# A change to a kernel

A Trainium2 kernel in raw Bass. Each change is traced through the code before it is run; then its result is given, and at the end why.

## The inputs

From the reference program:

~~~python
kernel_name = 'mk_xattn_seq_d2_seqx_r4_2575f5'
~~~

The reference program's inputs, by name, type and shape:

~~~text
x: float32 [16, 256, 512]
ctx_2048: float32 [16, 256, 512]
L0_xattn_theta_w: float32 [128, 256]
L0_xattn_theta_b: float32 [128]
L0_xattn_phi_w: float32 [128, 256]
L0_xattn_phi_b: float32 [128]
L0_xattn_g_w: float32 [128, 256]
L0_xattn_g_b: float32 [128]
L0_xattn_w_w: float32 [256, 128]
L0_xattn_w_b: float32 [256]
L0_xattn_bn_gamma: float32 [256]
L0_xattn_bn_beta: float32 [256]
L0_xattn_bn_mean: float32 [256]
L0_xattn_bn_var: float32 [256]
L1_xattn_Wq: float32 [32, 256]
L1_xattn_bq: float32 [32]
L1_xattn_Wk: float32 [32, 256]
L1_xattn_bk: float32 [32]
L1_xattn_Wv: float32 [256, 256]
L1_xattn_bv: float32 [256]
~~~

## The kernel

This version passes the check below.

~~~python
from collections import namedtuple
from contextlib import ExitStack
import concourse.bass as bass
from concourse import mybir
P = 128
F32 = mybir.dt.float32
F32R = mybir.dt.float32r
ALU = mybir.AluOpType
ACT = mybir.ActivationFunctionType
AX_X = mybir.AxisListType.X
EPS = 1e-5
WARM_UP, KEEP_WARM = 13, 14
COL_THETA_B, COL_BQ, COL_BK, COL_BV, COL_WB, COL_GAMMA, COL_BETA, COL_MEAN, COL_VAR = 0, 1, 2, 3, 5, 7, 9, 11, 13
COLS = 15
class Batch(namedtuple("Batch", "pair parity")):
    def number(self):
        return self.pair * 2 + self.parity
    def plus(self, n):
        both = self.parity + n
        return Batch(self.pair + both // 2, both % 2)
def count(batch, per_batch, done):
    return batch.number() * per_batch + done
def xattn_kernel(nc, x, ctx, vectors, w_pgv, w_pack_a, w_pack_b, CI, D, out):
    B, C, N = x.shape
    A_COLS, B_COLS = w_pack_a.shape[1], w_pack_b.shape[1]
    CK, NT, REP = C // P, N // P, P // D
    PG = 2 * CI
    assert CI == P and N == 512 and PG + C == 512 and REP == NT and B % 2 == 0
    x_rows = x.rearrange("b (k p) n -> b p k n", p=P)
    ctx_rows = ctx.rearrange("b (k p) n -> b p k n", p=P)
    out_rows = out.rearrange("b (k p) n -> b k p n", p=P)
    with ExitStack() as stack:
        def sb(name, shape, dt=F32):
            return stack.enter_context(nc.sbuf_tensor(name, shape, dt))
        def ps(name):
            return stack.enter_context(nc.psum_tensor(name, [P, 512], F32))
        def sem(name):
            return stack.enter_context(nc.semaphore(name))
        s_ps = [ps(f"s_ps{j}") for j in range(NT)]
        pv_ps = [ps(f"pv_ps{c}") for c in range(CK)]
        ring_ps = [ps(f"ring_ps{r}") for r in range(2)]
        k_ps = pv_ps[0]
        q_ps, q_st_ps = s_ps[2], s_ps[3]
        RING = ["pgv0", "pgv1", "pgv2", "pgv3", "theta", "mt", "t1", "wy0", "wy1"]
        def bank(batch, item):
            return ring_ps[(batch.parity * len(RING) + RING.index(item)) % 2]
        def pt_bank(i, last_batch):
            return [ring_ps[0], ring_ps[1], s_ps[0], s_ps[1]][i] if last_batch else s_ps[i]
        vec = sb("vec", [P, COLS])
        pack_a = sb("pack_a", [P, A_COLS])
        pack_b = sb("pack_b", [P, B_COLS])
        def views(pack, widths):
            ends = [sum(widths[:n + 1]) for n in range(len(widths))]
            return [pack[:, end - width:end] for end, width in zip(ends, widths)]
        wk, bpg, ident = views(pack_a, (CK * P, PG, P))
        wtheta_raw, ww_raw, wq = views(pack_b, (CK * CI, CK * CI, CK * D))
        wk_raw, wq, wtheta_raw, ww_raw = (w.rearrange("p (k n) -> p k n", k=CK) for w in (wk, wq, wtheta_raw, ww_raw))
        pgv_raw = sb("pgv_raw", [P, CK, 512])
        pgv_wh = sb("pgv_wh", [P, CK, 512], F32R)
        pgv_wl = sb("pgv_wl", [P, CK, 512], F32R)
        wk_h = sb("wk_h", [P, CK, P], F32R)
        wk_l = sb("wk_l", [P, CK, P], F32R)
        wtheta_h = sb("wtheta_h", [P, CK, CI], F32R)
        wtheta_l = sb("wtheta_l", [P, CK, CI], F32R)
        ww_scaled = sb("ww_scaled", [P, CK, CI])
        ww = sb("ww", [P, C])
        stack_sel = {part: sb(f"sel_{part}", [P, NT, REP, D], F32R) for part in "hl"}
        STACK_GROUPS = {"h": (0, 2), "l": (1, 3)}
        K_LOW = slice(2 * D, 4 * D)
        bn = sb("bn", [P, 8, CK])
        bn_shift = sb("bn_shift", [P, CK])
        warm = sb("warm", [P, N], mybir.dt.bfloat16)
        exp_warm = sb("exp_warm", [P, CK])
        x_sb = [sb(f"x_sb{p}", [P, CK, N]) for p in range(2)]
        ctx_sb = [sb(f"ctx_sb{p}", [P, CK, N]) for p in range(2)]
        ctx_h = [sb(f"ctx_h{p}", [P, CK, N], F32R) for p in range(2)]
        ctx_l = [sb(f"ctx_l{p}", [P, CK, N], F32R) for p in range(2)]
        x_h = sb("x_h", [P, CK, N], F32R)
        x_l = sb("x_l", [P, CK, N], F32R)
        phig = sb("phig", [P, NT, PG])
        theta_h = sb("theta_h", [P, N], F32R)
        theta_l = sb("theta_l", [P, N], F32R)
        mt = sb("mt", [P, CI])
        t1_h = sb("t1_h", [P, C], F32R)
        t1_l = sb("t1_l", [P, C], F32R)
        x1 = [sb(f"x1_{p}", [P, CK, N]) for p in range(2)]
        v_h = [sb(f"v_h{p}", [P, NT, C], F32R) for p in range(2)]
        v_l = [sb(f"v_l{p}", [P, NT, C], F32R) for p in range(2)]
        q_h, q_l = sb("q_h", [P, P], F32R), sb("q_l", [P, P], F32R)
        k_st = [sb(f"k_st{p}", [P, N], F32R) for p in range(2)]
        q_st = sb("q_st", [P, N], F32R)
        negmax = sb("negmax", [P, NT])
        rowsum = sb("rowsum", [P, NT])
        rowinv = sb("rowinv", [P, NT])
        probs = sb("probs", [P, NT, N])
        pt_h = sb("pt_h", [P, NT, N], F32R)
        pt_l = sb("pt_l", [P, NT, N], F32R)
        out_sb = [sb(f"out_sb{p}", [P, CK, N]) for p in range(2)]
        vec_loaded, pack_a_loaded, pack_b_loaded = sem("vec_loaded"), sem("pack_a_loaded"), sem("pack_b_loaded")
        pgv_loaded = sem("pgv_loaded")
        ctx_loaded = [sem(f"ctx_loaded{p}") for p in range(2)]
        x_loaded = [sem(f"x_loaded{p}") for p in range(2)]
        stored = [sem(f"stored{p}") for p in range(2)]
        bn_steps, std_ready = sem("bn_steps"), sem("std_ready")
        ww_scaled_done, ww_ready, ww_saved = sem("ww_scaled_done"), sem("ww_ready"), sem("ww_saved")
        warm_filled, pgv_wh_done = sem("warm_filled"), sem("pgv_wh_done")
        weights_split, sel_steps = sem("weights_split"), sem("sel_steps")
        SEL_STEPS = len(stack_sel) + REP
        ctx_h_done, ctx_l_done = sem("ctx_h_done"), sem("ctx_l_done")
        x_h_done, x_l_done = sem("x_h_done"), sem("x_l_done")
        k_ready, pgv_ready, theta_ready, mt_ready = sem("k_ready"), sem("pgv_ready"), sem("theta_ready"), sem("mt_ready")
        t1_ready, wy_ready, q_ready = sem("t1_ready"), sem("wy_ready"), sem("q_ready")
        q_st_ready = sem("q_st_ready")
        s_ready, pt_ready, pv_ready = sem("s_ready"), sem("pt_ready"), sem("pv_ready")
        kh_saved, vh_saved, thetah_saved, mt_saved = sem("kh_saved"), sem("vh_saved"), sem("thetah_saved"), sem("mt_saved")
        t1h_saved, qh_saved, exp_done, probs_done_act = sem("t1h_saved"), sem("qh_saved"), sem("exp_done"), sem("probs_done_act")
        q_st_saved = sem("q_st_saved")
        pth_saved = sem("pth_saved")
        pgv_saved, x1_saved, negmax_done, rowinv_done = sem("pgv_saved"), sem("x1_saved"), sem("negmax_done"), sem("rowinv_done")
        ptl_saved, out_saved, probs_done_dve = sem("ptl_saved"), sem("out_saved"), sem("probs_done_dve")
        kl_saved, ql_saved, thetal_saved, t1l_saved = sem("kl_saved"), sem("ql_saved"), sem("thetal_saved"), sem("t1l_saved")
        block = stack.enter_context(nc.Block())
        def run_slots(eng, slot):
            slot(Batch(-1, 1), True, False)
            slot(Batch(0, 0), True, True)
            slot(Batch(0, 1), True, True)
            with eng.Fori(1, B // 2 - 1) as pair:
                slot(Batch(pair, 0), True, True)
                slot(Batch(pair, 1), True, True)
            slot(Batch(B // 2 - 1, 0), True, True)
            slot(Batch(B // 2 - 1, 1), False, True)
        def is_at_least(batch, n):
            return batch.number() >= n if isinstance(batch.pair, int) else True
        def is_at_most(batch, n):
            return batch.number() <= n if isinstance(batch.pair, int) else n >= B - 3
        def is_second(batch):
            return is_at_most(batch, 1) and is_at_least(batch, 1)
        @block.sync
        def _(sp):
            sp.dma_start(ctx_sb[0][:], ctx_rows[0]).then_inc(ctx_loaded[0], 16)
            sp.dma_start(pgv_raw[:], w_pgv.rearrange("(k p) n -> p k n", p=P)).then_inc(pgv_loaded, 16)
            sp.dma_start(pack_a[:], w_pack_a).then_inc(pack_a_loaded, 16)
            sp.dma_start(x_sb[0][:], x_rows[0]).then_inc(x_loaded[0], 16)
            sp.dma_start(pack_b[:], w_pack_b).then_inc(pack_b_loaded, 16)
            sp.dma_start(ctx_sb[1][:], ctx_rows[1]).then_inc(ctx_loaded[1], 16)
            sp.dma_start(x_sb[1][:], x_rows[1]).then_inc(x_loaded[1], 16)
            def slot(b, layer0, layer1):
                if not layer1:
                    return
                n, p = b.number(), b.parity
                if is_at_most(b, B - 3):
                    sp.wait_ge(ctx_h_done, count(b, 1, 1))
                    sp.wait_ge(ctx_l_done, count(b, 1, 1))
                    sp.dma_start(ctx_sb[p][:], ctx_rows[n + 2]).then_inc(ctx_loaded[p], 16)
                    sp.wait_ge(x1_saved, count(b, CK, CK))
                    sp.dma_start(x_sb[p][:], x_rows[n + 2]).then_inc(x_loaded[p], 16)
                for c in range(CK):
                    sp.wait_ge(out_saved, count(b, CK, c + 1))
                    sp.dma_start(out_rows[n, c], out_sb[p][:, c, :]).then_inc(stored[p], 16)
            run_slots(sp, slot)
            for p in range(2):
                sp.wait_ge(stored[p], 16 * CK * (B // 2))
        @block.gpsimd
        def _(pool):
            def split_low(b):
                pool.wait_ge(ctx_h_done, count(b, 1, 1))
                nc.gpsimd.tensor_tensor(ctx_l[b.parity][:], ctx_sb[b.parity][:], ctx_h[b.parity][:].bitcast(F32),
                                        ALU.subtract).then_inc(ctx_l_done, 1)
            def split_x(a):
                pool.wait_ge(x_h_done, count(a, 1, 1))
                nc.gpsimd.tensor_tensor(x_l[:], x_sb[a.parity][:], x_h[:].bitcast(F32), ALU.subtract).then_inc(x_l_done, 1)
            for sel in stack_sel.values():
                nc.gpsimd.memset(sel[:].bitcast(mybir.dt.uint32), 0).then_inc(sel_steps, 1)
            pool.wait_ge(sel_steps, len(stack_sel))
            pool.wait_ge(pack_a_loaded, 16)
            for key, groups in STACK_GROUPS.items():
                for g in groups:
                    nc.gpsimd.tensor_copy(stack_sel[key][:, :, g, :],
                                          ident.rearrange("p (j d) -> p j d", j=NT)).then_inc(sel_steps, 1)
            split_x(Batch(0, 0))
            def slot(b, layer0, layer1):
                if is_at_most(b, B - 3):
                    split_low(b.plus(2))
                    split_x(b.plus(2))
            run_slots(pool, slot)
        @block.scalar
        def _(act):
            act.dma_start(vec[:], vectors).then_inc(vec_loaded, 16)
            act.wait_ge(bn_steps, 1)
            nc.scalar.activation(bn[:, 1, :], bn[:, 0, :], ACT.Sqrt).then_inc(std_ready, 1)
            act.wait_ge(ctx_loaded[0], 16)
            nc.scalar.copy(ctx_h[0][:], ctx_sb[0][:]).then_inc(ctx_h_done, 1)
            act.wait_ge(pgv_loaded, 16)
            nc.scalar.copy(pgv_wh[:], pgv_raw[:]).then_inc(pgv_wh_done, 1)
            def save_k_high(a):
                act.wait_ge(k_ready, count(a, 1, 1))
                nc.scalar.activation(k_st[a.parity][:], k_ps[:], ACT.Identity,
                                     bias=vec[:, COL_BK:COL_BK + 1]).then_inc(kh_saved, 1)
            def save_v_high(a, j):
                act.wait_ge(pgv_ready, count(a, NT, j + 1))
                nc.scalar.copy(v_h[a.parity][:, j, :], bank(a, f"pgv{j}")[:, PG:]).then_inc(vh_saved, 1)
            def exponential(b, j):
                act.wait_ge(negmax_done, count(b, NT, j + 1))
                nc.scalar.activation(probs[:, j, :], s_ps[j][:], ACT.Exp, bias=negmax[:, j:j + 1],
                                     accum_out=rowsum[:, j:j + 1]).then_inc(exp_done, 1)
            def normalise(b, j):
                act.wait_ge(rowinv_done, count(b, 2, 2))
                nc.scalar.activation(probs[:, j, :], probs[:, j, :], ACT.Copy,
                                     scale=rowinv[:, j:j + 1]).then_inc(probs_done_act, 1)
            def save_pt_high(b, last_batch):
                for i in range(NT):
                    act.wait_ge(pt_ready, count(b, NT, i + 1))
                    nc.scalar.copy(pt_h[:, i, :], pt_bank(i, last_batch)[:]).then_inc(pth_saved, 1)
            def save_theta_high(a):
                act.wait_ge(theta_ready, count(a, 1, 1))
                nc.scalar.activation(theta_h[:], bank(a, "theta")[:], ACT.Identity,
                                     bias=vec[:, COL_THETA_B:COL_THETA_B + 1]).then_inc(thetah_saved, 1)
            def save_mt(a):
                act.wait_ge(mt_ready, count(a, 1, 1))
                nc.scalar.copy(mt[:], bank(a, "mt")[:, 0:CI]).then_inc(mt_saved, 1)
            def save_t1_high(a):
                act.wait_ge(t1_ready, count(a, 1, 1))
                nc.scalar.copy(t1_h[:], bank(a, "t1")[:, 0:C]).then_inc(t1h_saved, 1)
            def save_q_high(a):
                act.wait_ge(q_ready, count(a, 1, 1))
                nc.scalar.activation(q_h[:], q_ps[:, 0:P], ACT.Identity,
                                     bias=vec[:, COL_BQ:COL_BQ + 1]).then_inc(qh_saved, 1)
            def save_q_stacked(a):
                act.wait_ge(q_st_ready, count(a, 1, 1))
                nc.scalar.copy(q_st[:], q_st_ps[:]).then_inc(q_st_saved, 1)
            def slot(b, layer0, layer1):
                a = b.plus(1)
                if not layer1:
                    for j in range(NT):
                        save_v_high(a, j)
                    save_theta_high(a)
                    save_mt(a)
                    save_t1_high(a)
                    save_k_high(a)
                    nc.scalar.activation(exp_warm[:], bn[:, 1, :], ACT.Exp)
                    save_q_high(a)
                    save_k_high(a.plus(1))
                    save_v_high(a.plus(1), 0)
                    save_q_stacked(a)
                    save_v_high(a.plus(1), 1)
                elif is_second(a):
                    exponential(b, 0)
                    save_v_high(a, 2)
                    exponential(b, 1)
                    exponential(b, 2)
                    save_v_high(a, 3)
                    exponential(b, 3)
                    normalise(b, 2)
                    normalise(b, 3)
                    save_theta_high(a)
                    save_mt(a)
                    save_pt_high(b, False)
                    save_t1_high(a)
                    save_q_high(a)
                    save_q_stacked(a)
                elif layer0:
                    exponential(b, 0)
                    save_v_high(a, 0)
                    exponential(b, 1)
                    exponential(b, 2)
                    save_v_high(a, 1)
                    exponential(b, 3)
                    normalise(b, 2)
                    normalise(b, 3)
                    save_v_high(a, 2)
                    save_k_high(a)
                    save_v_high(a, 3)
                    save_pt_high(b, False)
                    save_theta_high(a)
                    save_mt(a)
                    save_t1_high(a)
                    save_q_high(a)
                    save_q_stacked(a)
                else:
                    for j in range(NT):
                        exponential(b, j)
                    save_pt_high(b, True)
            run_slots(act, slot)
        @block.vector
        def _(dve):
            def split_high(b):
                dve.wait_ge(ctx_loaded[b.parity], (b.pair + 1) * 16)
                nc.vector.tensor_copy(ctx_h[b.parity][:], ctx_sb[b.parity][:]).then_inc(ctx_h_done, 1)
            def split_x_high(a):
                dve.wait_ge(x_loaded[a.parity], (a.pair + 1) * 16)
                if is_at_least(a, 1):
                    dve.wait_ge(theta_ready, count(a.plus(-1), 1, 1))
                nc.vector.tensor_copy(x_h[:], x_sb[a.parity][:]).then_inc(x_h_done, 1)
            steps = [0]
            var, std, inv, sq, half, scale, diff, prod = (bn[:, k, :] for k in range(8))
            def step(instruction):
                steps[0] += 1
                instruction.then_inc(bn_steps, 1)
                dve.wait_ge(bn_steps, steps[0])
            def col(c):
                return vec[:, c:c + CK]
            def batch_norm():
                dve.wait_ge(std_ready, 1)
                step(nc.vector.reciprocal(inv, std))
                step(nc.vector.tensor_tensor(sq, inv, inv, ALU.mult))
                step(nc.vector.tensor_tensor(half, sq, var, ALU.mult))
                step(nc.vector.tensor_scalar(half, half, -0.5, 1.5, ALU.mult, ALU.add))
                step(nc.vector.tensor_tensor(inv, inv, half, ALU.mult))
                step(nc.vector.tensor_tensor(scale, inv, col(COL_GAMMA), ALU.mult))
                step(nc.vector.tensor_tensor(diff, col(COL_WB), col(COL_MEAN), ALU.subtract))
                step(nc.vector.tensor_tensor(prod, diff, scale, ALU.mult))
                step(nc.vector.tensor_tensor(bn_shift[:], prod, col(COL_BETA), ALU.add))
            def scale_ww():
                dve.wait_ge(pack_b_loaded, 16)
                for c in range(CK):
                    nc.vector.tensor_scalar(ww_scaled[:, c, :], ww_raw[:, c, :], scale[:, c:c + 1], 1.0 / N,
                                            ALU.mult, ALU.mult).then_inc(ww_scaled_done, 1)
            nc.vector.memset(warm[:], 0.0).then_inc(warm_filled, 1)
            dve.wait_ge(vec_loaded, 16)
            step(nc.vector.tensor_scalar(var, col(COL_VAR), EPS, None, ALU.add))
            batch_norm()
            dve.wait_ge(ctx_h_done, 1)
            nc.vector.tensor_tensor(ctx_l[0][:], ctx_sb[0][:], ctx_h[0][:].bitcast(F32), ALU.subtract).then_inc(ctx_l_done, 1)
            dve.wait_ge(pgv_wh_done, 1)
            nc.vector.tensor_tensor(pgv_wl[:], pgv_raw[:], pgv_wh[:].bitcast(F32), ALU.subtract).then_inc(weights_split, 1)
            split_x_high(Batch(0, 0))
            def split_weights(raw, high, low, done):
                dve.wait_ge(pack_b_loaded, 16)
                nc.vector.tensor_copy(high[:], raw).then_inc(weights_split, 1)
                dve.wait_ge(weights_split, done + 1)
                nc.vector.tensor_tensor(low[:], raw, high[:].bitcast(F32), ALU.subtract).then_inc(weights_split, 1)
            def save_ww():
                dve.wait_ge(ww_ready, 1)
                nc.vector.tensor_copy(ww[:], s_ps[1][:, 0:C]).then_inc(ww_saved, 1)
            def row_max(b, j):
                dve.wait_ge(s_ready, count(b, NT, j + 1))
                nc.vector.tensor_reduce(negmax[:, j:j + 1], s_ps[j][:], AX_X, ALU.max, negate=True).then_inc(negmax_done, 1)
            def row_inverse(b, h):
                dve.wait_ge(exp_done, count(b, NT, 2 * h + 2))
                nc.vector.reciprocal(rowinv[:, 2 * h:2 * h + 2], rowsum[:, 2 * h:2 * h + 2]).then_inc(rowinv_done, 1)
            def normalise(b, j):
                dve.wait_ge(rowinv_done, count(b, 2, j // 2 + 1))
                nc.vector.tensor_scalar(probs[:, j, :], probs[:, j, :], rowinv[:, j:j + 1], None,
                                        ALU.mult).then_inc(probs_done_dve, 1)
            def save_pgv(a, j):
                src = bank(a, f"pgv{j}")
                dve.wait_ge(vh_saved, count(a, NT, j + 1))
                nc.vector.tensor_tensor(phig[:, j, :], src[:, 0:PG], bpg, ALU.add)
                nc.vector.tensor_tensor(v_l[a.parity][:, j, :], src[:, PG:], v_h[a.parity][:, j, :].bitcast(F32),
                                        ALU.subtract).then_inc(pgv_saved, 1)
            def save_k_low(a):
                dve.wait_ge(kh_saved, count(a, 1, 1))
                low = k_st[a.parity][K_LOW]
                nc.vector.scalar_tensor_tensor(low, k_ps[K_LOW], vec[K_LOW, COL_BK:COL_BK + 1], low.bitcast(F32),
                                               ALU.add, ALU.subtract).then_inc(kl_saved, 1)
            def save_low(high_saved, a, src, bias, high, low, saved):
                dve.wait_ge(high_saved, count(a, 1, 1))
                if bias is None:
                    nc.vector.tensor_tensor(low[:], src, high[:].bitcast(F32), ALU.subtract).then_inc(saved, 1)
                else:
                    nc.vector.scalar_tensor_tensor(low[:], src, vec[:, bias:bias + 1], high[:].bitcast(F32),
                                                   ALU.add, ALU.subtract).then_inc(saved, 1)
            def save_x1(a, c):
                dve.wait_ge(wy_ready, count(a, CK, c + 1))
                if c == 0:
                    dve.wait_ge(x_loaded[a.parity], (a.pair + 1) * 16)
                nc.vector.scalar_tensor_tensor(x1[a.parity][:, c, :], bank(a, f"wy{c}")[:], bn_shift[:, c:c + 1],
                                               x_sb[a.parity][:, c, :], ALU.add, ALU.add).then_inc(x1_saved, 1)
            def save_out(b, c):
                dve.wait_ge(pv_ready, count(b, CK, c + 1))
                if c == 0 and is_at_least(b, 2):
                    dve.wait_ge(stored[b.parity], b.pair * (16 * CK))
                nc.vector.scalar_tensor_tensor(out_sb[b.parity][:, c, :], pv_ps[c][:], vec[:, COL_BV + c:COL_BV + c + 1],
                                               x1[b.parity][:, c, :], ALU.add, ALU.add).then_inc(out_saved, 1)
            def save_pt_low(b, last_batch):
                for i in range(NT):
                    dve.wait_ge(pth_saved, count(b, NT, i + 1))
                    nc.vector.tensor_tensor(pt_l[:, i, :], pt_bank(i, last_batch)[:], pt_h[:, i, :].bitcast(F32),
                                            ALU.subtract).then_inc(ptl_saved, 1)
            def finish(a, b):
                save_low(t1h_saved, a, bank(a, "t1")[:, 0:C], None, t1_h, t1_l, t1l_saved)
                if is_at_most(b, B - 3):
                    split_x_high(b.plus(2))
                for c in range(CK):
                    save_x1(a, c)
                save_out(b, 0)
                save_low(qh_saved, a, q_ps[:, 0:P], COL_BQ, q_h, q_l, ql_saved)
            def save_theta_low(a):
                save_low(thetah_saved, a, bank(a, "theta")[:], COL_THETA_B, theta_h, theta_l, thetal_saved)
            def slot(b, layer0, layer1):
                a = b.plus(1)
                if not layer1:
                    dve.wait_ge(pack_a_loaded, 16)
                    save_pgv(a, 0)
                    split_weights(wtheta_raw, wtheta_h, wtheta_l, 1)
                    save_pgv(a, 1)
                    split_weights(wk_raw, wk_h, wk_l, 3)
                    save_pgv(a, 2)
                    scale_ww()
                    save_pgv(a, 3)
                    save_ww()
                    split_high(a.plus(1))
                    save_theta_low(a)
                    save_low(t1h_saved, a, bank(a, "t1")[:, 0:C], None, t1_h, t1_l, t1l_saved)
                    save_k_low(a)
                    split_x_high(a.plus(1))
                    for c in range(CK):
                        save_x1(a, c)
                    save_low(qh_saved, a, q_ps[:, 0:P], COL_BQ, q_h, q_l, ql_saved)
                    save_k_low(a.plus(1))
                    save_pgv(a.plus(1), 0)
                    save_pgv(a.plus(1), 1)
                elif is_second(a):
                    row_max(b, 0)
                    row_max(b, 1)
                    save_pgv(a, 2)
                    row_max(b, 2)
                    row_max(b, 3)
                    row_inverse(b, 0)
                    save_pgv(a, 3)
                    row_inverse(b, 1)
                    normalise(b, 0)
                    normalise(b, 1)
                    save_theta_low(a)
                    split_high(b.plus(2))
                    save_pt_low(b, False)
                    finish(a, b)
                    save_out(b, 1)
                elif layer0:
                    for j in range(NT):
                        row_max(b, j)
                    save_pgv(a, 0)
                    row_inverse(b, 0)
                    save_pgv(a, 1)
                    row_inverse(b, 1)
                    normalise(b, 0)
                    normalise(b, 1)
                    save_pgv(a, 2)
                    save_k_low(a)
                    save_pgv(a, 3)
                    save_pt_low(b, False)
                    save_theta_low(a)
                    if is_at_most(b, B - 3):
                        split_high(b.plus(2))
                    finish(a, b)
                    if is_at_most(b, B - 3):
                        save_out(b, 1)
                else:
                    for j in range(NT):
                        row_max(b, j)
                    row_inverse(b, 0)
                    normalise(b, 0)
                    normalise(b, 1)
                    row_inverse(b, 1)
                    normalise(b, 2)
                    normalise(b, 3)
                    save_out(b.plus(-1), 1)
                    save_pt_low(b, True)
                    save_out(b, 0)
                    save_out(b, 1)
            run_slots(dve, slot)
        @block.tensor
        def _(pe):
            pe.wait_ge(warm_filled, 1)
            for _ in range(WARM_UP):
                nc.tensor.matmul(ring_ps[0][:], warm[:, 0:P], warm[:], start=True, stop=True)
            def transpose_ww():
                pe.wait_ge(pack_a_loaded, 16)
                pe.wait_ge(ww_scaled_done, CK)
                for c in range(CK):
                    last = nc.tensor.transpose(s_ps[1][:, c * P:(c + 1) * P], ww_scaled[:, c, :], ident)
                last.then_inc(ww_ready, 1)
            def split_product(dst, pairs, late_moving=True, late=None):
                order = ((0, 0), (1, 0), (0, 1)) if late_moving else ((0, 0), (0, 1), (1, 0))
                for n, (i, j) in enumerate(order):
                    if n == 2 and late:
                        pe.wait_ge(*late)
                    for m, (stationary, moving) in enumerate(pairs):
                        last = nc.tensor.matmul(dst, stationary[i], moving[j], start=(n == 0 and m == 0),
                                                stop=(n == 2 and m == len(pairs) - 1))
                return last
            def project_k(a):
                p = a.parity
                pe.wait_ge(ctx_l_done, count(a, 1, 1))
                if is_at_least(a, 2):
                    pe.wait_ge(out_saved, count(a.plus(-2), CK, 1))
                elif is_at_least(a, 1):
                    pe.wait_ge(kl_saved, count(a.plus(-1), 1, 1))
                if is_at_most(a, 0):
                    pe.wait_ge(weights_split, 5)
                split_product(k_ps[:], [((wk_h[:, kk, :], wk_l[:, kk, :]), (ctx_h[p][:, kk, :], ctx_l[p][:, kk, :]))
                                        for kk in range(CK)]).then_inc(k_ready, 1)
            def project_pgv(a, j):
                p = a.parity
                if j == 0:
                    pe.wait_ge(ctx_l_done, count(a, 1, 1))
                if j >= 2:
                    pe.wait_ge(pgv_saved, count(a, NT, j - 1))
                elif is_at_least(a, 1):
                    pe.wait_ge(x1_saved, count(a.plus(-1), CK, j + 1))
                first = is_at_most(a, 0) and j == 0
                if first:
                    pe.wait_ge(pgv_wh_done, 1)
                split_product(bank(a, f"pgv{j}")[:],
                              [((ctx_h[p][:, kk, j * P:(j + 1) * P], ctx_l[p][:, kk, j * P:(j + 1) * P]),
                                (pgv_wh[:, kk, :], pgv_wl[:, kk, :])) for kk in range(CK)],
                              late=(weights_split, 1) if first else None).then_inc(pgv_ready, 1)
            def project_theta(a):
                pe.wait_ge(x_l_done, count(a, 1, 1))
                pe.wait_ge(pgv_saved, count(a, NT, 3))
                if is_at_most(a, 0):
                    pe.wait_ge(weights_split, 3)
                split_product(bank(a, "theta")[:],
                              [((wtheta_h[:, kk, :], wtheta_l[:, kk, :]), (x_h[:, kk, :], x_l[:, kk, :]))
                               for kk in range(CK)]).then_inc(theta_ready, 1)
            def product_mt(a):
                pe.wait_ge(pgv_saved, count(a, NT, NT))
                for j in range(NT):
                    last = nc.tensor.matmul(bank(a, "mt")[:, 0:CI], phig[:, j, CI:PG], phig[:, j, 0:CI],
                                            start=(j == 0), stop=(j == NT - 1))
                last.then_inc(mt_ready, 1)
            def product_t1(a):
                pe.wait_ge(thetal_saved, count(a, 1, 1))
                pe.wait_ge(mt_saved, count(a, 1, 1))
                if is_at_most(a, 0):
                    pe.wait_ge(ww_saved, 1)
                nc.tensor.matmul(bank(a, "t1")[:, 0:C], mt[:], ww[:], start=True, stop=True).then_inc(t1_ready, 1)
            def product_wy(a, c):
                if c == 0:
                    pe.wait_ge(t1h_saved, count(a, 1, 1))
                cols = slice(c * P, (c + 1) * P)
                split_product(bank(a, f"wy{c}")[:],
                              [((t1_h[:, cols], t1_l[:, cols]), (theta_h[:], theta_l[:]))],
                              late_moving=False, late=(t1l_saved, count(a, 1, 1))).then_inc(wy_ready, 1)
            def project_q(a):
                pe.wait_ge(x1_saved, count(a, CK, CK))
                if is_at_most(a, 0):
                    pe.wait_ge(pack_b_loaded, 16)
                if is_at_least(a, 1):
                    pe.wait_ge(ptl_saved, count(a.plus(-1), NT, NT))
                for kk in range(CK):
                    for j in range(NT):
                        last = nc.tensor.matmul(q_ps[j * D:(j + 1) * D, 0:P], wq[:, kk, :],
                                                x1[a.parity][:, kk, j * P:(j + 1) * P],
                                                start=(kk == 0), stop=(kk == CK - 1), tile_position=(0, j * D))
                last.then_inc(q_ready, 1)
            def stack_q(a):
                pe.wait_ge(ql_saved, count(a, 1, 1))
                if is_at_most(a, 0):
                    pe.wait_ge(sel_steps, SEL_STEPS)
                for j in range(NT):
                    for part, src in (("h", q_h), ("l", q_l)):
                        last = nc.tensor.matmul(q_st_ps[:, j * P:(j + 1) * P],
                                                stack_sel[part][:, j].rearrange("p r d -> p (r d)"), src[:],
                                                start=(part == "h"), stop=(part == "l"))
                last.then_inc(q_st_ready, 1)
            def scores(b):
                pe.wait_ge(q_st_saved, count(b, 1, 1))
                pe.wait_ge(kl_saved, count(b, 1, 1))
                for j in range(NT):
                    nc.tensor.matmul(s_ps[j][:], q_st[:, j * P:(j + 1) * P], k_st[b.parity][:], start=True,
                                     stop=True).then_inc(s_ready, 1)
            def transpose_probs(b, last_batch):
                def block(i, j):
                    return nc.tensor.transpose(pt_bank(i, last_batch)[:, j * P:(j + 1) * P], probs[:, j, i * P:(i + 1) * P], ident)
                if last_batch:
                    for j in range(NT):
                        pe.wait_ge(probs_done_dve, count(b, 2, j + 1))
                        for i in range(NT):
                            done = block(i, j)
                            if j == NT - 1:
                                done.then_inc(pt_ready, 1)
                else:
                    pe.wait_ge(probs_done_dve, count(b, 2, 2))
                    pe.wait_ge(probs_done_act, count(b, 2, 2))
                    for i in range(NT):
                        for j in range(NT):
                            done = block(i, j)
                        done.then_inc(pt_ready, 1)
            def attend(b, c, steps):
                p = b.parity
                for step in steps:
                    i, n = divmod(step, 3)
                    if step == 0:
                        if c == 0 and is_at_most(b, B - 2):
                            pe.wait_ge(kl_saved, count(b.plus(1), 1, 1))
                        if is_at_least(b, 1):
                            pe.wait_ge(out_saved, count(b.plus(-1), CK, c + 1))
                    if c == 0 and n == 0:
                        pe.wait_ge(ptl_saved, count(b, NT, i + 1))
                    v, pt = ((v_h, pt_h), (v_h, pt_l), (v_l, pt_h))[n]
                    last = nc.tensor.matmul(pv_ps[c][:], v[p][:, i, c * P:(c + 1) * P], pt[:, i, :],
                                            start=(step == 0), stop=(step == 3 * NT - 1))
                if 3 * NT - 1 in steps:
                    last.then_inc(pv_ready, 1)
            def finish(a, b):
                attend(b, 0, range(0, 4))
                product_t1(a)
                attend(b, 0, range(4, 9))
                product_wy(a, 0)
                product_wy(a, 1)
                attend(b, 0, range(9, 3 * NT))
                attend(b, 1, range(0, 2))
                project_q(a)
                attend(b, 1, range(2, 7))
                stack_q(a)
                attend(b, 1, range(7, 3 * NT))
            def slot(b, layer0, layer1):
                a = b.plus(1)
                if not layer1:
                    for j in range(NT):
                        project_pgv(a, j)
                    project_theta(a)
                    transpose_ww()
                    product_mt(a)
                    project_k(a)
                    product_t1(a)
                    product_wy(a, 0)
                    product_wy(a, 1)
                    project_k(a.plus(1))
                    project_q(a)
                    project_pgv(a.plus(1), 0)
                    stack_q(a)
                    project_pgv(a.plus(1), 1)
                elif is_second(a):
                    scores(b)
                    project_pgv(a, 2)
                    project_pgv(a, 3)
                    project_theta(a)
                    product_mt(a)
                    transpose_probs(b, False)
                    finish(a, b)
                elif layer0:
                    scores(b)
                    project_pgv(a, 0)
                    project_pgv(a, 1)
                    project_k(a)
                    project_pgv(a, 2)
                    project_pgv(a, 3)
                    transpose_probs(b, False)
                    project_theta(a)
                    product_mt(a)
                    finish(a, b)
                else:
                    scores(b)
                    for _ in range(KEEP_WARM):
                        nc.tensor.matmul(ring_ps[0][:], warm[:, 0:P], warm[:], start=True, stop=True)
                    transpose_probs(b, True)
                    attend(b, 0, range(3 * NT))
                    attend(b, 1, range(3 * NT))
            run_slots(pe, slot)
def pack_vectors(C, CI, D, theta_b, bq, bk, over_c):
    import numpy as np
    cols = [theta_b.reshape(CI, 1), np.concatenate([bq] * (P // D)).reshape(P, 1),
            np.concatenate([bk] * (P // D)).reshape(P, 1)]
    cols += [v.reshape(C // P, P).T for v in over_c]
    return np.ascontiguousarray(np.concatenate(cols, axis=1))
def kernel(**inputs):
    import numpy as np
    import concourse.bacc as bacc
    from concourse.bass_utils import run_bass_kernel_spmd
    a = {k: np.asarray(v) for k, v in inputs.items()}
    B, C, N = a["x"].shape
    CI, D = a["L0_xattn_theta_w"].shape[0], a["L1_xattn_Wq"].shape[0]
    def rows_of(w):
        return w.reshape(C // P, P, -1).transpose(1, 0, 2).reshape(P, -1)
    vectors = pack_vectors(C, CI, D, a["L0_xattn_theta_b"], a["L1_xattn_bq"], a["L1_xattn_bk"],
                           [a["L1_xattn_bv"], a["L0_xattn_w_b"], a["L0_xattn_bn_gamma"],
                            a["L0_xattn_bn_beta"], a["L0_xattn_bn_mean"], a["L0_xattn_bn_var"]])
    b_pg = np.concatenate([a["L0_xattn_phi_b"], a["L0_xattn_g_b"]])
    arrays = {
        "x_dram": a["x"],
        "ctx_dram": a["ctx_2048"],
        "vectors_dram": vectors,
        "w_pgv_dram": np.concatenate([a["L0_xattn_phi_w"].T, a["L0_xattn_g_w"].T, a["L1_xattn_Wv"].T], axis=1),
        "w_pack_a_dram": np.concatenate([rows_of(np.tile(a["L1_xattn_Wk"].T, (1, P // D))), np.broadcast_to(b_pg, (P, 2 * CI)),
                                         np.eye(P, dtype=np.float32)], axis=1),
        "w_pack_b_dram": np.concatenate([rows_of(a["L0_xattn_theta_w"].T), rows_of(a["L0_xattn_w_w"]),
                                         rows_of(a["L1_xattn_Wq"].T)], axis=1),
    }
    arrays = {k: np.ascontiguousarray(v) for k, v in arrays.items()}
    nc = bacc.Bacc("TRN2", target_bir_lowering=False, num_devices=1)
    args = [nc.dram_tensor(k, v.shape, mybir.dt.from_np(v.dtype), kind="ExternalInput").ap() for k, v in arrays.items()]
    out = nc.dram_tensor("out_dram", (B, C, N), F32, kind="ExternalOutput").ap()
    xattn_kernel(nc, *args, CI, D, out)
    r = run_bass_kernel_spmd(nc, [arrays], core_ids=[0])
    return r.results[0]["out_dram"]
~~~

## The check

Each version is built for the chip and then run in the instruction-level simulator with its race detector on. The run must end, and the outputs must be finite and agree with the reference within bounds. A version can fail by a data race, a semaphore race, a deadlock, NaN or inf, wrong values, a read of memory that it has not written, or a refusal by the build. The simulator fills memory that was never written with NaN and refuses most reads of bytes that still belong to an earlier tile.

## Change 1, to the kernel above

~~~diff
--- before.py
+++ after.py
@@ -9,7 +9,7 @@
 ACT = mybir.ActivationFunctionType
 AX_X = mybir.AxisListType.X
 EPS = 1e-5
-WARM_UP, KEEP_WARM = 13, 14
+WARM_UP, KEEP_WARM = 13, 12
 COL_THETA_B, COL_BQ, COL_BK, COL_BV, COL_WB, COL_GAMMA, COL_BETA, COL_MEAN, COL_VAR = 0, 1, 2, 3, 5, 7, 9, 11, 13
 COLS = 15
 class Batch(namedtuple("Batch", "pair parity")):
@@ -64,9 +64,9 @@
         wtheta_l = sb("wtheta_l", [P, CK, CI], F32R)
         ww_scaled = sb("ww_scaled", [P, CK, CI])
         ww = sb("ww", [P, C])
-        stack_sel = {part: sb(f"sel_{part}", [P, NT, REP, D], F32R) for part in "hl"}
-        STACK_GROUPS = {"h": (0, 2), "l": (1, 3)}
-        K_LOW = slice(2 * D, 4 * D)
+        HALF = N // 2
+        stack_sel = sb("stack_sel", [P, 2, REP, D], F32R)
+        K_LOW = Q_LOW = slice(2 * D, 4 * D)
         bn = sb("bn", [P, 8, CK])
         bn_shift = sb("bn_shift", [P, CK])
         warm = sb("warm", [P, N], mybir.dt.bfloat16)
@@ -86,7 +86,7 @@
         x1 = [sb(f"x1_{p}", [P, CK, N]) for p in range(2)]
         v_h = [sb(f"v_h{p}", [P, NT, C], F32R) for p in range(2)]
         v_l = [sb(f"v_l{p}", [P, NT, C], F32R) for p in range(2)]
-        q_h, q_l = sb("q_h", [P, P], F32R), sb("q_l", [P, P], F32R)
+        q_parts = sb("q_parts", [P, HALF], F32R)
         k_st = [sb(f"k_st{p}", [P, N], F32R) for p in range(2)]
         q_st = sb("q_st", [P, N], F32R)
         negmax = sb("negmax", [P, NT])
@@ -105,7 +105,8 @@
         ww_scaled_done, ww_ready, ww_saved = sem("ww_scaled_done"), sem("ww_ready"), sem("ww_saved")
         warm_filled, pgv_wh_done = sem("warm_filled"), sem("pgv_wh_done")
         weights_split, sel_steps = sem("weights_split"), sem("sel_steps")
-        SEL_STEPS = len(stack_sel) + REP
+        SEL_STEPS = REP
+        ctx_l_part_done = sem("ctx_l_part_done")
         ctx_h_done, ctx_l_done = sem("ctx_h_done"), sem("ctx_l_done")
         x_h_done, x_l_done = sem("x_h_done"), sem("x_l_done")
         k_ready, pgv_ready, theta_ready, mt_ready = sem("k_ready"), sem("pgv_ready"), sem("theta_ready"), sem("mt_ready")
@@ -151,6 +152,8 @@
                 if is_at_most(b, B - 3):
                     sp.wait_ge(ctx_h_done, count(b, 1, 1))
                     sp.wait_ge(ctx_l_done, count(b, 1, 1))
+                    if is_at_most(b, 0):
+                        sp.wait_ge(ctx_l_part_done, 1)
                     sp.dma_start(ctx_sb[p][:], ctx_rows[n + 2]).then_inc(ctx_loaded[p], 16)
                     sp.wait_ge(x1_saved, count(b, CK, CK))
                     sp.dma_start(x_sb[p][:], x_rows[n + 2]).then_inc(x_loaded[p], 16)
@@ -169,14 +172,13 @@
             def split_x(a):
                 pool.wait_ge(x_h_done, count(a, 1, 1))
                 nc.gpsimd.tensor_tensor(x_l[:], x_sb[a.parity][:], x_h[:].bitcast(F32), ALU.subtract).then_inc(x_l_done, 1)
-            for sel in stack_sel.values():
-                nc.gpsimd.memset(sel[:].bitcast(mybir.dt.uint32), 0).then_inc(sel_steps, 1)
-            pool.wait_ge(sel_steps, len(stack_sel))
+            pool.wait_ge(ctx_h_done, 1)
+            nc.gpsimd.tensor_tensor(ctx_l[0][:, 1], ctx_sb[0][:, 1], ctx_h[0][:, 1].bitcast(F32),
+                                    ALU.subtract).then_inc(ctx_l_part_done, 1)
             pool.wait_ge(pack_a_loaded, 16)
-            for key, groups in STACK_GROUPS.items():
-                for g in groups:
-                    nc.gpsimd.tensor_copy(stack_sel[key][:, :, g, :],
-                                          ident.rearrange("p (j d) -> p j d", j=NT)).then_inc(sel_steps, 1)
+            by_part = ident.rearrange("p (l h d) -> p l h d", l=2, h=2)
+            for g in range(REP):
+                nc.gpsimd.tensor_copy(stack_sel[:, :, g, :], by_part[:, g % 2]).then_inc(sel_steps, 1)
             split_x(Batch(0, 0))
             def slot(b, layer0, layer1):
                 if is_at_most(b, B - 3):
@@ -223,7 +225,7 @@
                 nc.scalar.copy(t1_h[:], bank(a, "t1")[:, 0:C]).then_inc(t1h_saved, 1)
             def save_q_high(a):
                 act.wait_ge(q_ready, count(a, 1, 1))
-                nc.scalar.activation(q_h[:], q_ps[:, 0:P], ACT.Identity,
+                nc.scalar.activation(q_parts[:], q_ps[:, 0:HALF], ACT.Identity,
                                      bias=vec[:, COL_BQ:COL_BQ + 1]).then_inc(qh_saved, 1)
             def save_q_stacked(a):
                 act.wait_ge(q_st_ready, count(a, 1, 1))
@@ -299,7 +301,7 @@
                 dve.wait_ge(bn_steps, steps[0])
             def col(c):
                 return vec[:, c:c + CK]
-            def batch_norm():
+            def batch_norm_scale():
                 dve.wait_ge(std_ready, 1)
                 step(nc.vector.reciprocal(inv, std))
                 step(nc.vector.tensor_tensor(sq, inv, inv, ALU.mult))
@@ -307,6 +309,7 @@
                 step(nc.vector.tensor_scalar(half, half, -0.5, 1.5, ALU.mult, ALU.add))
                 step(nc.vector.tensor_tensor(inv, inv, half, ALU.mult))
                 step(nc.vector.tensor_tensor(scale, inv, col(COL_GAMMA), ALU.mult))
+            def batch_norm_shift():
                 step(nc.vector.tensor_tensor(diff, col(COL_WB), col(COL_MEAN), ALU.subtract))
                 step(nc.vector.tensor_tensor(prod, diff, scale, ALU.mult))
                 step(nc.vector.tensor_tensor(bn_shift[:], prod, col(COL_BETA), ALU.add))
@@ -318,9 +321,10 @@
             nc.vector.memset(warm[:], 0.0).then_inc(warm_filled, 1)
             dve.wait_ge(vec_loaded, 16)
             step(nc.vector.tensor_scalar(var, col(COL_VAR), EPS, None, ALU.add))
-            batch_norm()
+            batch_norm_scale()
             dve.wait_ge(ctx_h_done, 1)
-            nc.vector.tensor_tensor(ctx_l[0][:], ctx_sb[0][:], ctx_h[0][:].bitcast(F32), ALU.subtract).then_inc(ctx_l_done, 1)
+            nc.vector.tensor_tensor(ctx_l[0][:, 0], ctx_sb[0][:, 0], ctx_h[0][:, 0].bitcast(F32),
+                                    ALU.subtract).then_inc(ctx_l_done, 1)
             dve.wait_ge(pgv_wh_done, 1)
             nc.vector.tensor_tensor(pgv_wl[:], pgv_raw[:], pgv_wh[:].bitcast(F32), ALU.subtract).then_inc(weights_split, 1)
             split_x_high(Batch(0, 0))
@@ -353,6 +357,11 @@
                 low = k_st[a.parity][K_LOW]
                 nc.vector.scalar_tensor_tensor(low, k_ps[K_LOW], vec[K_LOW, COL_BK:COL_BK + 1], low.bitcast(F32),
                                                ALU.add, ALU.subtract).then_inc(kl_saved, 1)
+            def save_q_low(a):
+                dve.wait_ge(qh_saved, count(a, 1, 1))
+                low = q_parts[Q_LOW]
+                nc.vector.scalar_tensor_tensor(low, q_ps[Q_LOW, 0:HALF], vec[Q_LOW, COL_BQ:COL_BQ + 1], low.bitcast(F32),
+                                               ALU.add, ALU.subtract).then_inc(ql_saved, 1)
             def save_low(high_saved, a, src, bias, high, low, saved):
                 dve.wait_ge(high_saved, count(a, 1, 1))
                 if bias is None:
@@ -384,7 +393,7 @@
                 for c in range(CK):
                     save_x1(a, c)
                 save_out(b, 0)
-                save_low(qh_saved, a, q_ps[:, 0:P], COL_BQ, q_h, q_l, ql_saved)
+                save_q_low(a)
             def save_theta_low(a):
                 save_low(thetah_saved, a, bank(a, "theta")[:], COL_THETA_B, theta_h, theta_l, thetal_saved)
             def slot(b, layer0, layer1):
@@ -397,6 +406,7 @@
                     split_weights(wk_raw, wk_h, wk_l, 3)
                     save_pgv(a, 2)
                     scale_ww()
+                    batch_norm_shift()
                     save_pgv(a, 3)
                     save_ww()
                     split_high(a.plus(1))
@@ -406,7 +416,7 @@
                     split_x_high(a.plus(1))
                     for c in range(CK):
                         save_x1(a, c)
-                    save_low(qh_saved, a, q_ps[:, 0:P], COL_BQ, q_h, q_l, ql_saved)
+                    save_q_low(a)
                     save_k_low(a.plus(1))
                     save_pgv(a.plus(1), 0)
                     save_pgv(a.plus(1), 1)
@@ -470,11 +480,11 @@
                 for c in range(CK):
                     last = nc.tensor.transpose(s_ps[1][:, c * P:(c + 1) * P], ww_scaled[:, c, :], ident)
                 last.then_inc(ww_ready, 1)
-            def split_product(dst, pairs, late_moving=True, late=None):
+            def split_product(dst, pairs, late_moving=True, middle=(), late=()):
                 order = ((0, 0), (1, 0), (0, 1)) if late_moving else ((0, 0), (0, 1), (1, 0))
                 for n, (i, j) in enumerate(order):
-                    if n == 2 and late:
-                        pe.wait_ge(*late)
+                    for sem_ready, value in ((), middle, late)[n]:
+                        pe.wait_ge(sem_ready, value)
                     for m, (stationary, moving) in enumerate(pairs):
                         last = nc.tensor.matmul(dst, stationary[i], moving[j], start=(n == 0 and m == 0),
                                                 stop=(n == 2 and m == len(pairs) - 1))
@@ -492,19 +502,20 @@
                                         for kk in range(CK)]).then_inc(k_ready, 1)
             def project_pgv(a, j):
                 p = a.parity
-                if j == 0:
+                first = is_at_most(a, 0) and j == 0
+                if j == 0 and not first:
                     pe.wait_ge(ctx_l_done, count(a, 1, 1))
                 if j >= 2:
                     pe.wait_ge(pgv_saved, count(a, NT, j - 1))
                 elif is_at_least(a, 1):
                     pe.wait_ge(x1_saved, count(a.plus(-1), CK, j + 1))
-                first = is_at_most(a, 0) and j == 0
                 if first:
                     pe.wait_ge(pgv_wh_done, 1)
                 split_product(bank(a, f"pgv{j}")[:],
                               [((ctx_h[p][:, kk, j * P:(j + 1) * P], ctx_l[p][:, kk, j * P:(j + 1) * P]),
                                 (pgv_wh[:, kk, :], pgv_wl[:, kk, :])) for kk in range(CK)],
-                              late=(weights_split, 1) if first else None).then_inc(pgv_ready, 1)
+                              middle=((ctx_l_part_done, 1), (ctx_l_done, 1)) if first else (),
+                              late=((weights_split, 1),) if first else ()).then_inc(pgv_ready, 1)
             def project_theta(a):
                 pe.wait_ge(x_l_done, count(a, 1, 1))
                 pe.wait_ge(pgv_saved, count(a, NT, 3))
@@ -531,7 +542,7 @@
                 cols = slice(c * P, (c + 1) * P)
                 split_product(bank(a, f"wy{c}")[:],
                               [((t1_h[:, cols], t1_l[:, cols]), (theta_h[:], theta_l[:]))],
-                              late_moving=False, late=(t1l_saved, count(a, 1, 1))).then_inc(wy_ready, 1)
+                              late_moving=False, late=((t1l_saved, count(a, 1, 1)),)).then_inc(wy_ready, 1)
             def project_q(a):
                 pe.wait_ge(x1_saved, count(a, CK, CK))
                 if is_at_most(a, 0):
@@ -539,20 +550,20 @@
                 if is_at_least(a, 1):
                     pe.wait_ge(ptl_saved, count(a.plus(-1), NT, NT))
                 for kk in range(CK):
-                    for j in range(NT):
-                        last = nc.tensor.matmul(q_ps[j * D:(j + 1) * D, 0:P], wq[:, kk, :],
-                                                x1[a.parity][:, kk, j * P:(j + 1) * P],
-                                                start=(kk == 0), stop=(kk == CK - 1), tile_position=(0, j * D))
+                    for g in range(REP):
+                        h = g % 2
+                        last = nc.tensor.matmul(q_ps[g * D:(g + 1) * D, 0:HALF], wq[:, kk, :],
+                                                x1[a.parity][:, kk, h * HALF:(h + 1) * HALF],
+                                                start=(kk == 0), stop=(kk == CK - 1), tile_position=(0, g * D))
                 last.then_inc(q_ready, 1)
             def stack_q(a):
                 pe.wait_ge(ql_saved, count(a, 1, 1))
                 if is_at_most(a, 0):
                     pe.wait_ge(sel_steps, SEL_STEPS)
-                for j in range(NT):
-                    for part, src in (("h", q_h), ("l", q_l)):
-                        last = nc.tensor.matmul(q_st_ps[:, j * P:(j + 1) * P],
-                                                stack_sel[part][:, j].rearrange("p r d -> p (r d)"), src[:],
-                                                start=(part == "h"), stop=(part == "l"))
+                for h in range(2):
+                    last = nc.tensor.matmul(q_st_ps[:, h * HALF:(h + 1) * HALF],
+                                            stack_sel[:, h].rearrange("p r d -> p (r d)"), q_parts[:],
+                                            start=True, stop=True)
                 last.then_inc(q_st_ready, 1)
             def scores(b):
                 pe.wait_ge(q_st_saved, count(b, 1, 1))
@@ -587,8 +598,10 @@
                         if is_at_least(b, 1):
                             pe.wait_ge(out_saved, count(b.plus(-1), CK, c + 1))
                     if c == 0 and n == 0:
+                        pe.wait_ge(pth_saved, count(b, NT, i + 1))
+                    if c == 0 and n == 2:
                         pe.wait_ge(ptl_saved, count(b, NT, i + 1))
-                    v, pt = ((v_h, pt_h), (v_h, pt_l), (v_l, pt_h))[n]
+                    v, pt = ((v_h, pt_h), (v_l, pt_h), (v_h, pt_l))[n]
                     last = nc.tensor.matmul(pv_ps[c][:], v[p][:, i, c * P:(c + 1) * P], pt[:, i, :],
                                             start=(step == 0), stop=(step == 3 * NT - 1))
                 if 3 * NT - 1 in steps:
~~~

### Trace

1. The hunks, in diff order.
   - `KEEP_WARM` goes from 14 to 12 (matmuls into `ring_ps[0]`).
   - `stack_sel` goes from two tensors [P,4,4,32] to one [P,2,4,32]; `HALF = 256` and `Q_LOW` = partitions 64:128 are added.
   - `q_h`, `q_l` become `q_parts` [P,256].
   - `SEL_STEPS` becomes 4; semaphore `ctx_l_part_done` is new.
   - Sync: an extra wait before the reload of `ctx_sb[0]`.
   - GpSimd: the memsets go, chunk 1 of `ctx_l[0]` is computed here, and selectors come from `by_part`.
   - Scalar: `save_q_high` writes `q_parts` from 256 columns.
   - Vector: batch norm is cut in two, `ctx_l[0]` covers chunk 0 only, `save_q_low` is new.
   - Tensor: `split_product` takes `middle` and `late` tuples; `project_pgv` waits later for its first product; `project_q` and `stack_q` are rebuilt; `attend` swaps terms 1 and 2 and waits on `pth_saved`.

2. Keep-warm matmuls. Could `ring_ps[0]` still be in use by Vector? The last `project_q` waited on `x1_saved` at `count(a, CK, CK)`, so both wy banks had been read. Two fewer matmuls change no semaphore.

3. Selector contents. `by_part[:, g % 2]` fixes l, leaving [P, h, d]. Hence `stack_sel[p,h,g,d] = ident[p, (g%2)*64 + h*32 + d]`. For g=0 and g=2 the selected rows are 0..31 (h=0) or 32..63 (h=1); for g=1 and g=3 they are 64..95 or 96..127. All 2*4*32 columns are written by the four copies, so removing the memsets leaves no NaN. The copies write disjoint bytes and read only the DMA-loaded `ident` after `pack_a_loaded`. There is no Pool-to-Pool dependency across cores. Each copy adds one, giving 4 = `SEL_STEPS = REP`.

4. Contents of `q_parts`. `project_q` writes quadrant g from x1 columns `h*256:(h+1)*256`, h = g%2. Quadrants 0..3 therefore hold q halves 0,1,0,1. Scalar writes all 128 partitions rounded, with `bq` repeated every 32 rows. Vector then turns 64:128 into (q + bias) − high. So rows l*64 + h*32 + d hold part l of half h, exactly what step 3 selects. `q_st` quadrants become high, low, high, low, as in the old `STACK_GROUPS`. `k_st` has high, high, low, low, so the contraction over 128 rows gives all four products. Columns 0:256 and 256:512 cover the sequence in order. The values agree.

5. Do the PSUM groups in `project_q` damage one another? For kk=0 the four matmuls use `start=True` in quadrants 0..3; for kk=1 they accumulate. The Trainium skill's PSUM page gives the zero region as bank × written quadrants, so a start in quadrant 1 leaves quadrant 0's bits alone. Each output has 256 fp32 = 1 KiB of one bank. In `stack_q` the two starts share bank `s_ps[3]`. The second clears the bits of the first, but nothing accumulates afterwards and the data stays.

6. Ordering around `q_parts`. Scalar waits `q_ready` and increments `qh_saved`; Vector waits `qh_saved` before reading `q_ps[Q_LOW, 0:HALF]` and the in-place `low`; Tensor waits `ql_saved` before reading `q_parts`. Can the next batch's Scalar write overtake that read? It needs the next `q_ready`, incremented by a Tensor instruction issued after this `stack_q`. Matmuls complete in program order, so the write is later. The overwrite of `s_ps[2]` by `scores` follows the `ql_saved` wait. Columns 128:256 of `q_ps` are newly used; `ptl_saved` at NT of the previous batch protects the whole bank. The Vector operands all start at partition 64: one PSUM tensor, one SBUF tensor and an SBUF pointer scalar in the same quadrant, with F32R written to SBUF. Legal.

7. First `project_pgv`. The wait on `ctx_l_done` before pass 0 is gone. What orders the read of `ctx_h[0]`? Scalar executes `copy(ctx_h[0]...)` and then `copy(pgv_wh...)` with `pgv_wh_done`. The Trainium skill's TensorE page describes ACT as strict FIFO, and its PSUM page says engine-attached updates fire on completion. The second copy's increment therefore comes after the first copy. The passing code already relies on the same shape on Vector, where `phig` carries no increment and `pgv_saved` on the next instruction covers it. Pass 0 reads `ctx_h` and `pgv_wh`: both covered.

8. Pass 1 is order (1,0), which reads `ctx_l` as stationary. `middle` waits `ctx_l_part_done` 1 and `ctx_l_done` 1, covering chunk 1 from GpSimd and chunk 0 from Vector. Pass 2 reads `pgv_wl` after `weights_split` 1. For j=1..3 and `project_k` of batch 0, the same Tensor queue has already passed both waits. The generator `((), middle, late)[n]` unpacks pairs; the calls pass nested tuples with trailing commas, in `product_wy` too.

9. Reuse of the ctx buffers. GpSimd reads `ctx_sb[0]` and `ctx_h[0]` chunk 1. Sync at batch 0 waits `ctx_l_part_done` 1 before loading batch 2, so the DMA cannot overwrite the source. Vector's `split_high` of batch 2 waits `ctx_loaded[0]` at 32, which needs that DMA, so `ctx_h[0]` is safe. GpSimd's `split_low` of batch 2 waits `ctx_h_done` 3. That increment sits in slot (0,0) of Vector, after `save_theta_low(1)`, hence after Tensor's batch 0 reads of `ctx_l[0]`. In the loop body `is_at_most(b, 0)` is false for any B of 4 or more, so no stray wait arises.

10. Can `ctx_l_done` ≥ 1 be met by the wrong increment? GpSimd's first `ctx_l_done` increment, for batch 1, waits `ctx_h_done` 2, which Vector issues after its own chunk 0 operation. The order is fixed. `ctx_l_part_done` has a single increment.

11. Batch norm. `bn_steps` reaches 1 + 6 = 7 in `batch_norm_scale`, whose last `step` waits before `scale_ww` reads `scale`. The shift adds 8, 9, 10, each awaited, in the prologue before any `save_x1`. `bn[:, 1, :]` is not rewritten, so Scalar's `exp_warm` stays clean.

12. `attend`. For i=0..3 with c=0: n=0 waits `pth_saved` i+1 and reads `pt_h`; n=1 reads `v_l` and `pt_h`; n=2 waits `ptl_saved` i+1 and reads `pt_l`. Terms and operands match after the swap. `range(0,4)` ends at i=1, n=0, needing `pth_saved` 2 only. Was the stronger wait protecting something? `product_t1` has its own `thetal_saved` and `mt_saved`; the ring banks never overlap `s_ps` in these slots. `v_l` was covered by `pgv_saved` NT in `product_mt`, or in the first slots likewise. For c=1 every `ptl_saved` has passed. In the last batch `pt_bank` uses ring 0, ring 1, s0, s1 while attend writes only `pv_ps`, so no collision.

13. Deadlock. At start GpSimd waits for Scalar's `ctx_h`, which waits for a DMA only; Vector waits the same. Tensor's middle waits need those two. `batch_norm_shift` waits on Vector's own increments. The new `pth_saved` wait is implied by the old `ptl_saved`. No cycle. SBUF use falls by 3 KiB per partition.

14. Weighing. No fault was found. The riskiest new access is the pass 0 read of `ctx_h[0]` without its own semaphore, closed by `pgv_wh_done` on the later Scalar copy. Next is chunk 1 of `ctx_l[0]`, closed by `middle` and by Sync's extra wait. The selector layout was matched by index. The forecast is that the version passes.

Verdict before the run: it passes the check (chance of passing: 93 in 100).

### Result

The version passed the check.

## Why change 1 passed

A near version failed with a data race:

~~~text
RaceCondition: Single-core race (core 0)
WRITE(ctx_sb0) without proper synchronization with prior op READ(ctx_sb0) which is Pool instruction #6, but this WRITE is only synchronized with Pool instructions through #4. The current op is SDMA packets on HWDGE queue of SP (qSPDynamicHW) engines 0,1,2,3,4,5,6,7,8,9,10,11,12,13,14,15 (#7 on engine 0).
Prior Instruction I-159 :  PL TensorTensor wait:S[ctx_h_done]>=1 out=[dt.float32r@ctx_l0_set+512:[[1024, 128], [1, 512]]] in=[dt.float32@ctx_sb0_set+512:[[1024, 128], [1, 512]], dt.float32@ctx_h0_set+512:[[1024, 128], [1, 512]]] op=AluOpType.subtract  update:S[ctx_l_part_done]++1
[cut]
~~~

From that version to this one:

~~~diff
--- before.py
+++ after.py
@@ -153,4 +153,6 @@
                     sp.wait_ge(ctx_h_done, count(b, 1, 1))
                     sp.wait_ge(ctx_l_done, count(b, 1, 1))
+                    if is_at_most(b, 0):
+                        sp.wait_ge(ctx_l_part_done, 1)
                     sp.dma_start(ctx_sb[p][:], ctx_rows[n + 2]).then_inc(ctx_loaded[p], 16)
                     sp.wait_ge(x1_saved, count(b, CK, CK))
~~~

The weak point is the reload of `ctx_sb[0]`. The first `ctx_l[0]` used to be one Vector instruction, so `sp.wait_ge(ctx_l_done, count(b, 1, 1))` covered every reader that produced it. After the change Vector computes chunk 0 and raises `ctx_l_done`. GpSimd computes chunk 1 from `ctx_sb[0][:, 1]` and raises only `ctx_l_part_done`. At batch 0 the old wait asks for `ctx_l_done` at 1, which Vector's half alone meets.

The line that keeps this right is `sp.wait_ge(ctx_l_part_done, 1)` under `if is_at_most(b, 0):`, placed before `sp.dma_start(ctx_sb[p][:], ctx_rows[n + 2])`.

The near version differs by exactly those two lines. Its message names the pair: the DMA WRITE of `ctx_sb0` on the SP queue, and the READ by Pool instruction #6. I-159 is the TensorTensor with `ctx_sb0_set+512` as input and `S[ctx_l_part_done]++1` as update. The write was "only synchronized with Pool instructions through #4".

The deciding rule comes from the code and the message: a buffer may be reloaded only after waits or explicit drains that cover, directly or through other engines' waits, the reads of each compute engine that still reads it. Before the change, Vector was the sole engine computing that first `ctx_l[0]`, and `ctx_l_done` protected its read.

On a chip. No chip run of this version is shown, and a pass in the simulator leaves that open.

The trace in hindsight. The forecast was right. Step 9 decided it: it named the GpSimd read of `ctx_sb[0]` and the Sync wait that closes it, the same pair that the near version's message reports. One detail in step 12 is false. It says that `range(0,4)` ends "needing `pth_saved` 2 only"; step 2 of that range has n=2 and i=0, so `ptl_saved` at 1 is needed as well. The conclusion there stands, since `product_t1` has its own waits. Step 13 is also false where it says that Scalar's `ctx_h` "waits for a DMA only": Scalar first passes `act.wait_ge(bn_steps, 1)`, which Vector raises after `vec_loaded`. Vector in turn waits for `std_ready` from Scalar before its `ctx_h_done` wait. There is still no cycle, since that first Vector step needs only the `vec` DMA. The pass settles, for the simulator, the doubts over selector layout, `q_parts` and the pass 0 read of `ctx_h[0]`. The saving of 3 KiB recounts correctly: 4 KiB of selectors become 1 KiB, and 1 KiB of q tensors stays 1 KiB.

To carry over. When one instruction is split across two engines and the second half gets its own semaphore, check that every later overwrite of its inputs, DMA reloads included, is ordered after both halves, for example by its own waits on both semaphores or through a wait on something issued after such waits, and do not check only the readers of its result.
